# A change to a kernel

A Trainium2 kernel in raw Bass. Each change is traced through the code before it is run; then its result is given, and at the end why.

## The inputs

From the reference program:

~~~python
kernel_name = 'mk_gnn_resnorm_d2_gnn_r8_b397a4'
~~~

The reference program's inputs, by name, type and shape:

~~~text
x: float32 [2500, 256]
src: int32 [80000]
dst: int32 [80000]
edge_attr_64: float32 [80000, 64]
edge_type_8: int32 [80000]
L0_gnn_basis: float32 [4, 256, 256]
L0_gnn_comp: float32 [8, 4]
L0_gnn_loop_weight: float32 [256, 256]
L0_gnn_bias_param: float32 [256]
L1_gnn_W1: float32 [320, 256]
L1_gnn_b1: float32 [256]
L1_gnn_W2: float32 [256, 256]
L1_gnn_b2: float32 [256]
L1_gnn_Wg: float32 [320, 256]
L1_gnn_bg: float32 [256]
L1_gnn_gamma: float32 [256]
L1_gnn_beta: float32 [256]
~~~

## The kernel

This version passes the check below. Parts that the changes do not touch are left out, as marked.

~~~python
from contextlib import ExitStack
import concourse.bass as bass
from concourse import mybir
F32 = mybir.dt.float32
F32R = mybir.dt.float32r
I32 = mybir.dt.int32
ALU = mybir.AluOpType
ACT = mybir.ActivationFunctionType
# ... lines 9 to 14 stand in the diff
def build(nc, x, xT, src, dst, etype, edge_T, basis, comp, loop_w, bias0,
          W1, b1, W2, b2, Wg, bg, gamma, beta, out):
    N, D = x.shape
    G = src.shape[0]
    TILES = G * GROUP
    DE = edge_T.shape[0]
    NB, NR = basis.shape[0], comp.shape[0]
    C = D // P
    NT = N // NODE_TILE
    PAIRS = G // 2
    NWIN = 2 * -(-N // (2 * WIN))
    NPAD = NWIN * WIN
    KB = C * NB
    assert G % 2 == 1 and NT * NODE_TILE == N and NT % 2 == 0 and 2 * DE == P and KB == 8
    GE = GROUP * P
    h_table = nc.dram_tensor("node_table", [N, 2 * D], F32, kind="Internal").ap()
    x1_dram = nc.dram_tensor("x1_rows", [N, D], F32, kind="Internal").ap()
    ctx = ExitStack()
    with ctx:
        def sb(name, shape, dt=F32):
            return ctx.enter_context(nc.sbuf_tensor(name, shape, dt))
        def sem(name):
            return ctx.enter_context(nc.semaphore(name))
        bank = [ctx.enter_context(nc.psum_tensor(f"bank{i}", [P, 512], F32)) for i in range(8)]
        ident = sb("ident", [P, P])
        iota = sb("iota", [P, NPAD])
        ones_r = sb("ones_r", [64, P], F32R)
# ... lines 42 to 48 stand in the diff
        base_row = sb("base_row", [1, P], I32)
        span_f = sb("span_f", [1, 2])
        span_i = sb("span_i", [1, 2], I32)
        basis_sb = sb("basis_sb", [P, KB, D])
        loop_sb = sb("loop_sb", [P, C, D])
# ... lines 54 to 61 left out
        w2 = sb("w2", [P, C, D])
        w2_hi = sb("w2_hi", [P, C, D], F32R)
        w2_lo = sb("w2_lo", [P, C, D], F32R)
        b2_two = sb("b2_two", [64, D])
        b2_r = sb("b2_r", [64, D], F32R)
# ... lines 67 to 88 stand in the diff
            size = 1
            for n in shape:
                size *= n
            cuts.append(cuts[-1] + size)
            assert cuts[-1] <= 4 * GROUP * D
            return rows_flat[:, cuts[-2]:cuts[-1]]
        stage = cut(2, KB, NODE_TILE).rearrange("p (q k n) -> p q k n", q=2, k=KB)
        table_s = cut(2, 2 * D).rearrange("p (q n) -> p q n", q=2)
        y = cut(2, D).rearrange("p (q n) -> p q n", q=2)
        y2 = cut(2, D).rearrange("p (q n) -> p q n", q=2)
        x1_s = cut(2, D).rearrange("p (q n) -> p q n", q=2)
        x1T = cut(2, C, NODE_TILE).rearrange("p (q c n) -> p q c n", q=2, c=C)
        xT_s = sb("xT_s", [P, 2, C, NODE_TILE])
        x_s = sb("x_s", [P, 2, D])
        stats = sb("stats", [P, 2, 6])
        mv = sb("mv", [P, 2, 2])
        std = sb("std", [P, 2, 1])
        rstd = sb("rstd", [P, 2, 1])
        eps = sb("eps", [P, 1])
        ident_set, iota_set, consts = sem("ident_set"), sem("iota_set"), sem("consts")
        edges_in, weights_in, b2_in = sem("edges_in"), sem("weights_in"), sem("b2_in")
        pool_zeroed, floats_ready, iota_ready = sem("pool_zeroed"), sem("floats_ready"), sem("iota_ready")
        ext_ready, ext_turned, ext2_ready, span_ready, wide_ready, plan_wide, widest_ready, plan_ready = (
# ... lines 112 to 119 stand in the diff
        hot0_ready, whot_ready, sum0_ready, sum0_added, layer0_summed = (
            sem("hot0_ready"), sem("whot_ready"), sem("sum0_ready"), sem("sum0_added"), sem("layer0_summed"))
        node_in = [sem(f"node_in{q}") for q in range(2)]
        staged, mixed, mix_used, y_ready, stats_ready, var_ready, std_ready, rstd_ready = (
            sem("staged"), sem("mixed"), sem("mix_used"), sem("y_ready"), sem("stats_ready"), sem("var_ready"),
            sem("std_ready"), sem("rstd_ready"))
        x1_ready, x1_turned, x1T_ready = sem("x1_ready"), sem("x1_turned"), sem("x1T_ready")
        table_mm, table_ready = sem("table_mm"), sem("table_ready")
        x1_out, table_out = [sem(f"x1_out{q}") for q in range(2)], [sem(f"table_out{q}") for q in range(2)]
# ... lines 129 to 141 stand in the diff
            sem(f"f_{s}") for s in ("sum", "stats", "var", "std", "rstd", "norm", "scaled", "shifted", "res"))
        out_ready, passed = sem("out_ready"), sem("passed")
# ... lines 144 to 156 stand in the diff
            with eng.Fori(1, NT // 2 - 1) as i:
                step(0, 2 * i, i)
                step(1, 2 * i + 1, i)
# ... lines 160 to 176 stand in the diff
                return None
            return 2 * i + (k - lag) // GROUP, ((k - lag) // GROUP) % 2
        def settle(eng):
            eng.sem_inc(passed, 1)
        def nodes(n):
            return bass.ds(n * NODE_TILE, NODE_TILE)
# ... lines 183 to 197 stand in the diff
            def node_tile(q, n, i):
                sp.wait_ge(x1_ready, n + 1)
                sp.dma_start(x1_dram[nodes(n), :], x1_s[0:NODE_TILE, q, :]).then_inc(x1_out[q], 16)
                if not (static(n) and n >= NT - 2):
                    sp.wait_ge(mixed, n + 1)
                    sp.wait_ge(mix_used, n + 1)
                    load_nodes(q, n + 2)
                sp.wait_ge(table_ready, n + 1)
                sp.dma_start(h_table[nodes(n), :], table_s[0:NODE_TILE, q, :]).then_inc(table_out[q], 16)
            load_nodes(0, 0)
            load_nodes(1, 1)
# ... lines 209 to 224 stand in the diff
                sp.dma_start(x_s[0:NODE_TILE, q, :], x1_dram[nodes(n), :]).then_inc(x1_in[q], 16)
            def out_tile(q, n, i):
                sp.wait_ge(out_ready, n + 1)
                sp.dma_start(out[nodes(n), :], x1_s[0:NODE_TILE, q, :]).then_inc(out_done[q], 16)
                if not (static(n) and n >= NT - 2):
                    load_x1(q, n + 2)
            sp.wait_ge(mix_used, NT)
            load_x1(0, 0)
            load_x1(1, 1)
            node_pairs(sp, out_tile)
            for q in range(2):
                sp.wait_ge(out_done[q], 16 * (NT // 2))
# ... lines 237 to 270 stand in the diff
                return v.rearrange("(o n) -> o n", o=1).to_broadcast([P, n])
            for to, at in [
                (basis_sb[:, 0:NB, :], basis[:, 0:P, :].rearrange("b p n -> p b n")),
                (basis_sb[:, NB:KB, :], basis[:, P:D, :].rearrange("b p n -> p b n")),
# ... lines 275 to 298 left out
            def node_tile(q, n, i):
                act.wait_ge(var_ready, n + 1)
                act.activation(std[0:NODE_TILE, q, :], mv[0:NODE_TILE, q, 1:2], ACT.Sqrt,
                               bias=eps[0:NODE_TILE, 0:1]).then_inc(std_ready, 1)
# ... lines 303 to 308 left out
                act.activation(x1T[:, q, :, :].rearrange("p c n -> p (c n)"), bank[2 + q][:, 0:C * NODE_TILE],
                               ACT.Copy).then_inc(x1T_ready, 1)
# ... lines 311 to 313 left out
            def split_hi(g, q, i):
                act.wait_ge(edge_in[q], 32 * (i + 1))
                if not (static(g) and g < 2):
# ... lines 317 to 336 stand in the diff
            def out_tile(q, n, i):
                for h in range(2):
                    act.wait_ge(f_var, 2 * n + 1 + h)
                    act.activation(std[0:NODE_TILE, q, :], mv[0:NODE_TILE, q, 1:2], ACT.Sqrt,
                                   bias=eps[0:NODE_TILE, 0:1]).then_inc(f_std, 1)
# ... lines 342 to 348 left out
        def _(pe):
            pe.wait_ge(ident_set, 1)
            pe.wait_ge(ext_ready, 2)
            for s in range(2):
                pe.transpose(bank[s][0:G, 0:P], ext[:, s, 0:G], ident[:, :]).then_inc(ext_turned, 1)
            pe.wait_ge(wide_ready, 2)
            for s in range(2):
# ... lines 356 to 379 stand in the diff
                    if first:
                        for w in range(2):
                            step(q, w, w, True)
                    with pe.Fori(1 if first else 0, windows // 2 - 1) as w:
                        for v in range(2):
# ... lines 385 to 391 stand in the diff
                layer0(NWIN)
            pe.wait_ge(weights_in, 16 * 15)
            def mix(q, n, i):
# ... lines 395 to 401 left out
                for c in range(C):
                    last = pe.matmul(bank[q][0:NODE_TILE, 0:D], xT_s[:, q, c, :], loop_sb[:, c, :],
                                     start=False, stop=(c == C - 1))
                last.then_inc(mixed, 1)
            def node_tile(q, n, i):
# ... lines 407 to 411 left out
                for c in range(C):
                    last = pe.transpose(bank[2 + q][:, c * NODE_TILE:(c + 1) * NODE_TILE],
                                        x1_s[0:NODE_TILE, q, c * P:(c + 1) * P], ident[0:NODE_TILE, 0:NODE_TILE])
                last.then_inc(x1_turned, 1)
# ... lines 416 to 418 left out
                for c in range(C):
                    last = pe.matmul(bank[4 + q][0:NODE_TILE, :], x1T[:, q, c, :], wx[:, c, :],
                                     start=(c == 0), stop=(c == C - 1))
                last.then_inc(table_mm, 1)
            mix(0, 0, 0)
# ... lines 424 to 448 stand in the diff
                        for c in range(C):
# ... lines 450 to 457 stand in the diff
                        to = bank[4 + two][:, 0:D]
# ... lines 459 to 484 stand in the diff
            with pe.Else():
                layer1(NWIN)
            def out_tile(q, n, i):
                pe.wait_ge(sum_staged, n + 1)
                if not (static(n) and n < 2):
                    pe.wait_ge(f_sum, n - 1)
                for c in range(C):
                    last = pe.transpose(bank[2 + q][0:NODE_TILE, c * P:(c + 1) * P], stage[:, q, c, :], ident[:, :])
                last.then_inc(sum_turned, 1)
            node_pairs(pe, out_tile)
        @block.vector
        def _(dve):
            dve.memset(zero[:, :], 0.0).then_inc(consts, 1)
            dve.memset(b2_two[:, :], 0.0).then_inc(consts, 1)
# ... lines 499 to 506 stand in the diff
            dve.tensor_reduce(ext[:, 0, 0:G], by_group, AX.X, ALU.min).then_inc(ext_ready, 1)
            dve.tensor_reduce(ext[:, 1, 0:G], by_group, AX.X, ALU.max).then_inc(ext_ready, 1)
            dve.wait_ge(ext_turned, 2)
            dve.tensor_reduce(ext2[0:G, 0:1], bank[0][0:G, 0:P], AX.X, ALU.min).then_inc(ext2_ready, 1)
            dve.tensor_reduce(ext2[0:G, 1:2], bank[1][0:G, 0:P], AX.X, ALU.max).then_inc(ext2_ready, 1)
            dve.wait_ge(ext2_ready, 2)
            dve.tensor_tensor(ext2[0:G, 2:3], ext2[0:G, 1:2], ext2[0:G, 0:1], ALU.subtract).then_inc(span_ready, 1)
            dve.wait_ge(span_ready, 1)
            dve.tensor_copy(ext_wide[0:G, 0, :], ext2[0:G, 0:1].to_broadcast([G, P])).then_inc(wide_ready, 1)
            dve.tensor_copy(ext_wide[0:G, 1, :], ext2[0:G, 2:3].to_broadcast([G, P])).then_inc(wide_ready, 1)
            dve.wait_ge(plan_wide, 2)
            dve.tensor_copy(base_row[0:1, 0:G], bank[2][0:1, 0:G]).then_inc(plan_ready, 1)
            dve.tensor_reduce(span_f[0:1, 0:1], bank[3][0:1, 0:G], AX.X, ALU.max).then_inc(widest_ready, 1)
# ... lines 520 to 526 stand in the diff
            widest = dve.value_load(span_i[0:1, 0:1], min_val=0, max_val=N)
            dve.wait_ge(sums_zero, KB + C)
# ... lines 529 to 538 stand in the diff
            def layer0(windows):
                def comp_of_edges(q, g):
                    dve.tensor_tensor(
                        type_hot[:, :, :],
                        typ_f[:, bass.ds(g * GROUP, GROUP)].rearrange("p (j o) -> p j o", o=1).to_broadcast([P, GROUP, NR]),
                        iota[:, 0:NR].rearrange("p (o r) -> p o r", o=1).to_broadcast([P, GROUP, NR]),
                        ALU.is_equal).then_inc(type_hot_ready, 1)
                    dve.wait_ge(type_hot_ready, g + 1)
                    shape = [P, GROUP, NB, NR]
                    dve.tensor_tensor(
                        comp_prod[:, :, :, :],
                        type_hot[:, :, :].rearrange("p j (o r) -> p j o r", o=1).to_broadcast(shape),
                        comp_T[:, :, :].rearrange("p (o b) r -> p o b r", o=1).to_broadcast(shape),
                        ALU.mult).then_inc(comp_prod_ready, 1)
                    dve.wait_ge(comp_prod_ready, g + 1)
# ... lines 554 to 560 stand in the diff
                    shape = [P, GROUP, NB, WIN]
                    dve.tensor_tensor(
                        whot[:, slot, :, :, :],
                        hot[:, slot, :, :].rearrange("p j (o w) -> p j o w", o=1).to_broadcast(shape),
                        comp_e[:, q, :, :].rearrange("p j (b o) -> p j b o", o=1).to_broadcast(shape),
                        ALU.mult).then_inc(whot_ready, 1)
                def add(slot, s, base):
                    dve.wait_ge(sum0_ready, s + 1)
                    if not (static(s) and s == 0):
                        dve.wait_ge(sum0_added, s)
                    to = sumT0[:, :, bass.ds(base, WIN)]
                    dve.tensor_tensor(to, to, bank[6 + slot][:, 0:KB * WIN].rearrange("p (k w) -> p k w", k=KB),
                                      ALU.add).then_inc(sum0_added, 1)
                def release_rows():
# ... lines 575 to 604 stand in the diff
                layer0(1)
            with dve.Else():
                layer0(NWIN)
# ... lines 608 to 610 left out
            dve.tensor_copy(w2_hi[:, :, :], w2[:, :, :]).then_inc(w_hi, 1)
            dve.tensor_copy(b2_r[:, :], b2_two[:, :]).then_inc(w_hi, 1)
            dve.wait_ge(w_hi, 3)
            dve.tensor_tensor(we_lo[:, :], we[:, :], we_hi[:, :].bitcast(F32), ALU.subtract).then_inc(split_w, 2)
            dve.tensor_tensor(w2_lo[:, :, :], w2[:, :, :], w2_hi[:, :, :].bitcast(F32), ALU.subtract).then_inc(split_w, 2)
            dve.tensor_tensor(b2_r[32:33, :], b2_two[32:33, :], b2_r[32:33, :].bitcast(F32),
                              ALU.subtract).then_inc(split_w, 2)
# ... lines 618 to 637 left out
            def node_tile(q, n, i):
# ... lines 639 to 647 left out
                dve.tensor_tensor(table_s[0:T, q, :], bank[4 + q][0:T, :], bx_bc[0:T, :], ALU.add).then_inc(table_ready, 1)
            mixed_rows(0, 0, 0)
            node_pairs(dve, node_tile)
            def split_lo(g, q):
                dve.wait_ge(edge_hi, g + 1)
                dve.tensor_tensor(edge_r[DE:P, q, :], edge_f[DE:P, q, :], edge_r[DE:P, q, :].bitcast(F32),
                                  ALU.subtract).then_inc(edge_split, 1)
            def layer1(windows):
                split_lo(0, 0)
# ... lines 657 to 712 stand in the diff
            with dve.If(widest < WIN):
                layer1(1)
            with dve.Else():
                layer1(NWIN)
            def out_tile(q, n, i):
                dve.wait_ge(sum_turned, n + 1)
                dve.wait_ge(x1_in[q], 16 * (i + 1))
                dve.tensor_tensor(y[0:T, q, :], bank[2 + q][0:T, 0:D], x_s[0:T, q, :], ALU.add).then_inc(f_sum, 1)
# ... lines 721 to 739 left out
def kernel(x, src, dst, edge_attr_64, edge_type_8, L0_gnn_basis, L0_gnn_comp, L0_gnn_loop_weight,
# ... lines 741 to 746 left out
    N, D = x.shape
# ... lines 748 to 755 left out
        "dst": laid(np.asarray(dst).reshape(tiles, P).T),
        "etype": laid(np.asarray(edge_type_8).reshape(tiles, P).T),
# ... lines 758 to 770 left out
~~~

## The check

Each version is built for the chip and then run in the instruction-level simulator with its race detector on. The run must end, and the outputs must be finite and agree with the reference within bounds. A version can fail by a data race, a semaphore race, a deadlock, NaN or inf, wrong values, a read of memory that it has not written, or a refusal by the build. The simulator fills memory that was never written with NaN and refuses most reads of bytes that still belong to an earlier tile. The race detector takes semaphore waits and drains, with what follows from them, as order. Queue order serves between TensorE's matmuls and transposes, except in the row-tile case below; on another engine it does not order a compute instruction's write after an earlier compute instruction's read, whatever the distance. It also counts as data races, when nothing orders them, two engines on one PSUM bank and 32-partition quadrant, reads included; two matmuls from different row tiles of one tiling mode into one bank and quadrant; and two Pool instructions in which different Q7 cores both read or both write the same 16 partitions, the cores being counted from each operand's start partition. A wait on an engine's compute instruction covers its earlier compute instructions. Most reads of SBUF or PSUM bytes last written under another tensor's name are refused, padding included.

## Change 1, to the kernel above

~~~diff
--- before.py
+++ after.py
@@ -9,6 +9,7 @@
 AX = mybir.AxisListType
 P = 128
 GROUP = 5
+RING0 = 4
 WIN = 32
 NODE_TILE = 125
 EPS = 1e-5
@@ -42,7 +43,7 @@
         zero = sb("zero", [P, 1])
         dst_f = sb("dst_f", [P, TILES])
         typ_f = sb("typ_f", [P, TILES])
-        src_slot = sb("src_slot", [P, 2, GROUP], I32)
+        src_slot = sb("src_slot", [P, RING0, GROUP], I32)
         ext = sb("ext", [P, 2, P])
         ext2 = sb("ext2", [P, 4])
         ext_wide = sb("ext_wide", [P, 2, P])
@@ -67,22 +68,29 @@
         gamma_bc = sb("gamma_bc", [P, D])
         beta_bc = sb("beta_bc", [P, D])
         rows = sb("rows", [P, 2 * GROUP, 2 * D])
-        sumT0 = sb("sumT0", [P, KB, NPAD])
         sumT1 = sb("sumT1", [P, C, NPAD])
-        type_hot = sb("type_hot", [P, GROUP, NR])
-        comp_prod = sb("comp_prod", [P, GROUP, NB, NR])
-        comp_e = sb("comp_e", [P, 2, GROUP, NB])
         hot = sb("hot", [P, 2, GROUP, WIN])
-        whot = sb("whot", [P, 2, GROUP, NB, WIN])
+        hot_r = sb("hot_r", [P, 2, GROUP, WIN], F32R)
+        ctx0 = ExitStack()
+        with ctx0:
+            def sb0(name, shape, dt=F32):
+                return ctx0.enter_context(nc.sbuf_tensor(name, shape, dt))
+            sumT0 = sb0("sumT0", [P, KB, NPAD])
+            iota_i = sb0("iota_i", [P, NPAD], I32)
+            dst_i = sb0("dst_i", [P, TILES], I32)
+            typ_i = sb0("typ_i", [P, TILES], I32)
+            type_hot = sb0("type_hot", [P, GROUP, NR])
+            comp_prod = sb0("comp_prod", [P, GROUP, NB, NR])
+            comp_e = sb0("comp_e", [P, 2, GROUP, NB])
+            whot = sb0("whot", [P, 2, GROUP, NB, WIN])
         edge_f = sb("edge_f", [P, 2, GE])
         edge_r = sb("edge_r", [P, 2, GE], F32R)
-        h_hi = sb("h_hi", [P, 2, D], F32R)
-        h_lo = sb("h_lo", [P, 2, D], F32R)
-        msg = sb("msg", [P, 2 * GROUP, D])
-        iota_i = msg[:, :, :].rearrange("p t n -> p (t n)").bitcast(I32)
-        edge_words = edge_f[:, :, :].rearrange("p q n -> p (q n)").bitcast(I32)
-        dst_i, typ_i = edge_words[:, 0:TILES], edge_words[:, TILES:2 * TILES]
-        assert NPAD == 2 * GROUP * D and 2 * TILES <= 2 * GE
+        h_hi = sb("h_hi", [P, GROUP, D], F32R)
+        h_lo = sb("h_lo", [P, GROUP, D], F32R)
+        msg = sb("msg", [P, GROUP, D])
+        msg_hi = sb("msg_hi", [P, 2 * GROUP, D], F32R)
+        msg_lo = sb("msg_lo", [P, 2 * GROUP, D], F32R)
+        sum_rows = sb("sum_rows", [WIN, D])
         rows_flat = rows[:, :, :].rearrange("p t n -> p (t n)")
         cuts = [0]
         def cut(*shape):
@@ -112,8 +120,8 @@
             sem("ext_ready"), sem("ext_turned"), sem("ext2_ready"), sem("span_ready"), sem("wide_ready"),
             sem("plan_wide"), sem("widest_ready"), sem("plan_ready"))
         sums_zero, comp_turned, split_w, w_hi = sem("sums_zero"), sem("comp_turned"), sem("split_w"), sem("w_hi")
-        src0_in = [sem(f"src0_in{q}") for q in range(2)]
-        x_in = [sem(f"x_in{q}") for q in range(2)]
+        src0_in = [sem(f"src0_in{q}") for q in range(RING0)]
+        x_in = [sem(f"x_in{q}") for q in range(RING0)]
         x_used = sem("x_used")
         type_hot_ready, comp_prod_ready, comp_e_ready = (
             sem("type_hot_ready"), sem("comp_prod_ready"), sem("comp_e_ready"))
@@ -129,13 +137,15 @@
         src1_in = [sem(f"src1_in{q}") for q in range(2)]
         edge_in = [sem(f"edge_in{q}") for q in range(2)]
         edge_hi, edge_split = sem("edge_hi"), sem("edge_split")
-        row_in = [sem(f"row_in{q}") for q in range(2)]
+        row_in = [sem(f"row_in{q}") for q in range(2 * GROUP)]
         z_ready, pre_ready, gate_ready, turned = (
             sem("z_ready"), sem("pre_ready"), sem("gate_ready"), sem("turned"))
         hi_ready, lo_ready, core_ready, msg_ready = (
             sem("hi_ready"), sem("lo_ready"), sem("core_ready"), sem("msg_ready"))
-        hot1_ready, sum1_ready, sum1_added, layer1_summed = (
-            sem("hot1_ready"), sem("sum1_ready"), sem("sum1_added"), sem("layer1_summed"))
+        msg_hi_ready, msg_lo_ready = sem("msg_hi_ready"), sem("msg_lo_ready")
+        hot1_ready, sum1_ready, sum1_kept, sum1_turned, sum1_added, layer1_summed = (
+            sem("hot1_ready"), sem("sum1_ready"), sem("sum1_kept"), sem("sum1_turned"), sem("sum1_added"),
+            sem("layer1_summed"))
         x1_in = [sem(f"x1_in{q}") for q in range(2)]
         sum_staged, sum_turned = sem("sum_staged"), sem("sum_turned")
         f_sum, f_stats, f_var, f_std, f_rstd, f_norm, f_scaled, f_shifted, f_res = (
@@ -144,13 +154,14 @@
         out_done = [sem(f"out_done{q}") for q in range(2)]
         def static(v):
             return isinstance(v, int)
-        def pairs(eng, step):
-            step(0, 0, 0)
-            step(1, 1, 0)
-            with eng.Fori(1, PAIRS) as i:
-                step(0, 2 * i, i)
-                step(1, 2 * i + 1, i)
-            step(0, G - 1, PAIRS)
+        def rounds(eng, ring, step):
+            for q in range(ring):
+                step(q, q, 0)
+            with eng.Fori(1, G // ring) as i:
+                for q in range(ring):
+                    step(q, ring * i + q, i)
+            for q in range(G % ring):
+                step(q, G - G % ring + q, G // ring)
         def node_pairs(eng, step):
             step(0, 0, 0)
             step(1, 1, 0)
@@ -160,17 +171,18 @@
             step(0, NT - 2, NT // 2 - 1)
             step(1, NT - 1, NT // 2 - 1)
         def ticks(eng, tick):
-            for k in range(2 * GROUP):
-                tick(k, 0)
-            with eng.Fori(1, PAIRS) as i:
+            for i in range(2):
                 for k in range(2 * GROUP):
                     tick(k, i)
-            for k in range(2 * GROUP):
+            with eng.Fori(2, PAIRS) as i:
+                for k in range(2 * GROUP):
+                    tick(k, i)
+            for k in range(3 * GROUP):
                 tick(k, PAIRS)
         def tile_at(k, i, lag):
             if static(i) and not 0 <= 2 * GROUP * i + k - lag < TILES:
                 return None
-            return 2 * GROUP * i + (k - lag), (k - lag) % (2 * GROUP), (k - lag) % 2
+            return 2 * GROUP * i + (k - lag), (k - lag) % (2 * GROUP), (k - lag) % GROUP, (k - lag) % 2
         def group_at(k, i, lag):
             at = tile_at(k, i, lag)
             if at is None or (k - lag) % GROUP:
@@ -183,15 +195,15 @@
         block = ctx.enter_context(nc.Block())
         @block.sync
         def _(sp):
-            sp.dma_start(dst_i, dst).then_inc(edges_in, 16)
-            sp.dma_start(typ_i, etype).then_inc(edges_in, 16)
+            sp.dma_start(dst_i[:, :], dst).then_inc(edges_in, 16)
+            sp.dma_start(typ_i[:, :], etype).then_inc(edges_in, 16)
             sp.dma_start(comp_bc[:, :],
                          comp.rearrange("(o r) b -> o (r b)", o=1).to_broadcast([P, NR * NB])).then_inc(edges_in, 16)
             def load_src0(q, g, i):
-                if not (static(g) and g < 2):
+                if not (static(g) and g < RING0):
                     sp.wait_ge(x_in[q], 16 * GROUP * i)
                 sp.dma_start(src_slot[:, q, :], src[g, :, :]).then_inc(src0_in[q], 16)
-            pairs(sp, load_src0)
+            rounds(sp, RING0, load_src0)
             def load_nodes(q, n):
                 sp.dma_start(xT_s[:, q, :, :], xT[:, :, nodes(n)]).then_inc(node_in[q], 16)
                 sp.dma_start(x_s[0:NODE_TILE, q, :], x[nodes(n), :]).then_inc(node_in[q], 16)
@@ -209,16 +221,15 @@
             node_pairs(sp, node_tile)
             def load_edges(q, g, i):
                 if not (static(g) and g < 2):
-                    sp.wait_ge(row_in[q], 16 * GROUP * i)
+                    for j in range(GROUP):
+                        sp.wait_ge(row_in[q * GROUP + j], 16 * i)
                 sp.dma_start(src_slot[:, q, :], src[g, :, :]).then_inc(src1_in[q], 16)
                 if not (static(g) and g < 2):
                     sp.wait_ge(edge_split, g - 1)
                 for half in range(2):
                     sp.dma_start(edge_f[half * DE:(half + 1) * DE, q, :],
                                  edge_T[:, bass.ds(g * GE, GE)]).then_inc(edge_in[q], 16)
-            sp.wait_ge(x_in[0], 16 * GROUP * (PAIRS + 1))
-            sp.wait_ge(x_in[1], 16 * GROUP * PAIRS)
-            pairs(sp, load_edges)
+            rounds(sp, 2, load_edges)
             for q in range(2):
                 sp.wait_ge(x1_out[q], 16 * (NT // 2))
             def load_x1(q, n):
@@ -237,34 +248,47 @@
         @block.gpsimd
         def _(pool):
             pool.memset(ident[:, :], 0.0).then_inc(pool_zeroed, 1)
-            pool.iota(iota_i, [[1, NPAD]], base=0, channel_multiplier=0).then_inc(iota_set, 1)
+            pool.iota(iota_i[:, :], [[1, NPAD]], base=0, channel_multiplier=0).then_inc(iota_set, 1)
             pool.wait_ge(pool_zeroed, 1)
             pool.affine_select(out=ident[:, :], in_=ident[:, :], compare_op=ALU.not_equal, fill=1.0,
                                base=0, pattern=[[-1, P]], channel_multiplier=1).then_inc(ident_set, 1)
+            x_slots = rows[:, :, :].rearrange("p t (h n) -> p (t h) n", h=2)
             def gather_x(q, g, i):
                 pool.wait_ge(src0_in[q], 16 * (i + 1))
-                if not (static(g) and g < 2):
-                    pool.wait_ge(x_used, g - 1)
-                settle(pool)
+                if not (static(g) and g < RING0):
+                    pool.wait_ge(x_used, g - (RING0 - 1))
+                    settle(pool)
                 for j in range(GROUP):
                     pool.indirect_dma_start(
-                        out=rows[:, q * GROUP + j, 0:D], out_offset=None, in_=x,
+                        out=x_slots[:, q * GROUP + j, :], out_offset=None, in_=x,
                         in_offset=bass.IndirectOffsetOnAxis(ap=src_slot[:, q, j:j + 1], axis=0)).then_inc(x_in[q], 16)
-            pairs(pool, gather_x)
-            def gather_rows(q, g, i):
-                pool.wait_ge(src1_in[q], 16 * (i + 1))
-                if not (static(g) and g < 2):
-                    pool.wait_ge(msg_ready, GROUP * (g - 1))
-                settle(pool)
-                for j in range(GROUP):
-                    pool.indirect_dma_start(
-                        out=rows[:, q * GROUP + j, :], out_offset=None, in_=h_table,
-                        in_offset=bass.IndirectOffsetOnAxis(ap=src_slot[:, q, j:j + 1], axis=0)).then_inc(row_in[q], 16)
+            rounds(pool, RING0, gather_x)
             for q in range(2):
                 pool.wait_ge(table_out[q], 16 * (NT // 2))
                 pool.wait_ge(x1_out[q], 16 * (NT // 2))
-            pool.wait_ge(x_used, G)
-            pairs(pool, gather_rows)
+            def gather_row(k, i, lag):
+                t, ten, five, _ = tile_at(k, i, lag)
+                if at := group_at(k, i, lag):
+                    pool.wait_ge(src1_in[at[1]], 16 * (i + (k - lag) // (2 * GROUP) + 1))
+                    settle(pool)
+                if not (static(t) and t < 2 * GROUP):
+                    pool.wait_ge(msg_ready, t - (2 * GROUP - 1))
+                    settle(pool)
+                pool.indirect_dma_start(
+                    out=rows[:, ten, :], out_offset=None, in_=h_table,
+                    in_offset=bass.IndirectOffsetOnAxis(ap=src_slot[:, ten // GROUP, five:five + 1], axis=0)
+                ).then_inc(row_in[ten], 16)
+            def tick(k, i):
+                if tile_at(k, i, -GROUP):
+                    gather_row(k, i, -GROUP)
+                if at := tile_at(k, i, 6):
+                    t, ten, five, _ = at
+                    pool.wait_ge(msg_hi_ready, t + 1)
+                    pool.tensor_tensor(msg_lo[:, ten, :], msg[:, five, :], msg_hi[:, ten, :].bitcast(F32),
+                                       ALU.subtract).then_inc(msg_lo_ready, 1)
+            for t in range(GROUP):
+                gather_row(t, 0, 0)
+            ticks(pool, tick)
         @block.scalar
         def _(act):
             def row(v, n):
@@ -317,20 +341,47 @@
                     act.wait_ge(z_ready, GROUP * (g - 1))
                 act.activation(edge_r[:, q, :], edge_f[:, q, :], ACT.Copy).then_inc(edge_hi, 1)
             split_hi(0, 0, 0)
-            def tick(k, i):
-                if at := group_at(k, i, -3):
-                    split_hi(*at, i + (k + 3) // (2 * GROUP))
-                if at := tile_at(k, i, 0):
-                    t, ten, two = at
-                    act.wait_ge(pre_ready, t + 1)
-                    act.activation(rows[:, ten, D:2 * D], rows[:, ten, D:2 * D], ACT.Sigmoid).then_inc(gate_ready, 1)
-                if at := tile_at(k, i, 1):
-                    t, ten, two = at
-                    act.wait_ge(turned, t + 1)
-                    if not (static(t) and t < 2):
-                        act.wait_ge(core_ready, t - 1)
-                    act.activation(h_hi[:, two, :], bank[2 + two][:, 0:D], ACT.Relu).then_inc(hi_ready, 1)
-            ticks(act, tick)
+            widest = act.value_load(span_i[0:1, 0:1], min_val=0, max_val=N)
+            def layer1(windows):
+                def keep(s):
+                    act.wait_ge(sum1_ready, s + 1)
+                    if not (static(s) and s == 0):
+                        act.wait_ge(sum1_turned, s)
+                    act.activation(sum_rows[:, :], bank[6][0:WIN, 0:D], ACT.Copy).then_inc(sum1_kept, 1)
+                def tick(k, i):
+                    if at := group_at(k, i, -3):
+                        split_hi(*at, i + (k + 3) // (2 * GROUP))
+                    if at := tile_at(k, i, 1):
+                        t, ten, _, _ = at
+                        act.wait_ge(pre_ready, t + 1)
+                        act.activation(rows[:, ten, D:2 * D], rows[:, ten, D:2 * D], ACT.Sigmoid).then_inc(gate_ready, 1)
+                    if at := tile_at(k, i, 5):
+                        t, ten, five, _ = at
+                        if (at := group_at(k, i, 5)) and not (static(at[0]) and at[0] < 2):
+                            act.wait_ge(sum1_ready, (at[0] - 1) * windows)
+                        act.wait_ge(msg_ready, t + 1)
+                        act.activation(msg_hi[:, ten, :], msg[:, five, :], ACT.Copy).then_inc(msg_hi_ready, 1)
+                    if at := tile_at(k, i, 1):
+                        t, _, five, two = at
+                        act.wait_ge(turned, t + 1)
+                        if not (static(t) and t < GROUP):
+                            act.wait_ge(core_ready, t - (GROUP - 1))
+                        act.activation(h_hi[:, five, :], bank[2 + two][:, 0:D], ACT.Relu).then_inc(hi_ready, 1)
+                    if windows == 1:
+                        if at := group_at(k, i, 12):
+                            keep(at[0])
+                    elif at := group_at(k, i, 11):
+                        g, q = at
+                        settle(act)
+                        if static(g) and g == 0:
+                            keep(0)
+                        with act.Fori(1 if static(g) and g == 0 else 0, windows) as w:
+                            keep(g * windows + w)
+                ticks(act, tick)
+            with act.If(widest < WIN):
+                layer1(1)
+            with act.Else():
+                layer1(NWIN)
             act.wait_ge(layer1_summed, 1)
             def stage_sum1(q, n):
                 act.activation(stage[:, q, 0:C, :], sumT1[:, :, nodes(n)], ACT.Copy).then_inc(sum_staged, 1)
@@ -356,24 +407,23 @@
                 pe.matmul(bank[2 + s][:, 0:G], ext_wide[0:G, s, :], ident[0:G, 0:G]).then_inc(plan_wide, 1)
             pe.wait_ge(plan_ready, 2)
             widest = pe.value_load(span_i[0:1, 0:1], min_val=0, max_val=N)
-            def group_sums(rhs, lhs, to, width):
-                for c in range(C):
-                    for j in range(GROUP):
-                        last = pe.matmul(to[:, c * width:(c + 1) * width], lhs(j, c), rhs(j),
-                                         start=(j == 0), stop=(j == GROUP - 1))
-                return last
+            x_slots = rows[:, :, :].rearrange("p t (h n) -> p (t h) n", h=2)
             def layer0(windows):
                 def step(q, slot, s, first):
                     pe.wait_ge(whot_ready, s + 1)
                     if not first:
                         pe.wait_ge(sum0_added, s - 1)
-                    return group_sums(lambda j: whot[:, slot, j, :, :].rearrange("p b w -> p (b w)"),
-                                      lambda j, c: rows[:, q * GROUP + j, c * P:(c + 1) * P],
-                                      bank[6 + slot], NB * WIN).then_inc(sum0_ready, 1)
+                    for c in range(C):
+                        for j in range(GROUP):
+                            last = pe.matmul(bank[6 + slot][:, c * NB * WIN:(c + 1) * NB * WIN],
+                                             x_slots[:, q * GROUP + j, c * P:(c + 1) * P],
+                                             whot[:, slot, j, :, :].rearrange("p b w -> p (b w)"),
+                                             start=(j == 0), stop=(j == GROUP - 1))
+                    last.then_inc(sum0_ready, 1)
                 def group(q, g, i):
                     pe.wait_ge(x_in[q], 16 * GROUP * (i + 1))
                     if windows == 1:
-                        step(q, q, g, static(g) and g < 2)
+                        step(q, q % 2, g, static(g) and g < 2)
                         return
                     first = static(g) and g == 0
                     settle(pe)
@@ -385,7 +435,7 @@
                             step(q, v, g * windows + 2 * w + v, False)
                     step(q, 0, g * windows + windows - 2, False)
                     step(q, 1, g * windows + windows - 1, False)
-                pairs(pe, group)
+                rounds(pe, RING0, group)
             with pe.If(widest < WIN):
                 layer0(1)
             with pe.Else():
@@ -424,25 +474,36 @@
             node_pairs(pe, node_tile)
             pe.wait_ge(split_w, 6)
             def layer1(windows):
-                def step(q, slot, s, first):
+                def sums(q, slot, s):
                     pe.wait_ge(hot1_ready, s + 1)
-                    if not first:
-                        pe.wait_ge(sum1_added, s - 1)
-                    return group_sums(lambda j: hot[:, slot, j, :],
-                                      lambda j, c: msg[:, q * GROUP + j, c * P:(c + 1) * P],
-                                      bank[6 + slot], WIN).then_inc(sum1_ready, 1)
+                    if not (static(s) and s == 0):
+                        pe.wait_ge(sum1_kept, s)
+                    for j in range(GROUP):
+                        for part in (msg_hi, msg_lo):
+                            last = pe.matmul(bank[6][0:WIN, 0:D], hot_r[:, slot, j, :], part[:, q * GROUP + j, :],
+                                             start=(j == 0 and part is msg_hi),
+                                             stop=(j == GROUP - 1 and part is msg_lo))
+                    last.then_inc(sum1_ready, 1)
+                def turn(s):
+                    pe.wait_ge(sum1_kept, s + 1)
+                    if not (static(s) and s == 0):
+                        pe.wait_ge(sum1_added, s)
+                    for c in range(C):
+                        last = pe.transpose(bank[7][:, c * WIN:(c + 1) * WIN], sum_rows[:, c * P:(c + 1) * P],
+                                            ident[0:WIN, 0:WIN])
+                    last.then_inc(sum1_turned, 1)
                 def tick(k, i):
                     if at := tile_at(k, i, 0):
-                        t, ten, two = at
+                        t, ten, five, two = at
                         if at := group_at(k, i, 0):
                             pe.wait_ge(edge_split, at[0] + 1)
                         if not (static(t) and t < 2):
                             pe.wait_ge(pre_ready, t - 1)
-                        lhs = edge_r[:, ten // GROUP, (ten % GROUP) * P:(ten % GROUP + 1) * P]
+                        lhs = edge_r[:, ten // GROUP, five * P:(five + 1) * P]
                         pe.matmul(bank[two][:, :], lhs, we_hi[:, :], start=True, stop=False)
                         pe.matmul(bank[two][:, :], lhs, we_lo[:, :], start=False, stop=True).then_inc(z_ready, 1)
                     if at := tile_at(k, i, 1):
-                        t, ten, two = at
+                        t, ten, _, two = at
                         pe.wait_ge(pre_ready, t + 1)
                         if not (static(t) and t < 2):
                             pe.wait_ge(lo_ready, t - 1)
@@ -450,8 +511,8 @@
                             last = pe.transpose(bank[2 + two][:, c * P:(c + 1) * P],
                                                 rows[:, ten, c * P:(c + 1) * P], ident[:, :])
                         last.then_inc(turned, 1)
-                    if at := tile_at(k, i, 2):
-                        t, ten, two = at
+                    if at := tile_at(k, i, 3):
+                        t, _, five, two = at
                         pe.wait_ge(lo_ready, t + 1)
                         if not (static(t) and t < 2):
                             pe.wait_ge(msg_ready, t - 1)
@@ -459,26 +520,29 @@
                         pe.matmul(to, ones_r[:, :], b2_r[:, :], start=True, stop=False)
                         for c in range(C):
                             part = slice(c * P, (c + 1) * P)
-                            pe.matmul(to, h_hi[:, two, part], w2_hi[:, c, :], start=False, stop=False)
-                            pe.matmul(to, h_hi[:, two, part], w2_lo[:, c, :], start=False, stop=False)
-                            last = pe.matmul(to, h_lo[:, two, part], w2_hi[:, c, :], start=False, stop=(c == C - 1))
+                            pe.matmul(to, h_hi[:, five, part], w2_hi[:, c, :], start=False, stop=False)
+                            pe.matmul(to, h_hi[:, five, part], w2_lo[:, c, :], start=False, stop=False)
+                            last = pe.matmul(to, h_lo[:, five, part], w2_hi[:, c, :], start=False, stop=(c == C - 1))
                         last.then_inc(core_ready, 1)
-                    if at := group_at(k, i, 8):
+                    if at := group_at(k, i, 11):
                         g, q = at
-                        pe.wait_ge(msg_ready, GROUP * (g + 1))
+                        pe.wait_ge(msg_lo_ready, GROUP * (g + 1))
                         if windows == 1:
-                            step(q, q, g, static(g) and g < 2)
+                            sums(q, q, g)
                         else:
+                            settle(pe)
                             first = static(g) and g == 0
-                            settle(pe)
                             if first:
-                                for w in range(2):
-                                    step(q, w, w, True)
-                            with pe.Fori(1 if first else 0, windows // 2 - 1) as w:
+                                sums(q, 0, 0)
+                                turn(0)
+                                sums(q, 1, 1)
+                                turn(1)
+                            with pe.Fori(1 if first else 0, windows // 2) as w:
                                 for v in range(2):
-                                    step(q, v, g * windows + 2 * w + v, False)
-                            step(q, 0, g * windows + windows - 2, False)
-                            step(q, 1, g * windows + windows - 1, False)
+                                    sums(q, v, g * windows + 2 * w + v)
+                                    turn(g * windows + 2 * w + v)
+                    if windows == 1 and (at := group_at(k, i, 13)):
+                        turn(at[0])
                 ticks(pe, tick)
             with pe.If(widest < WIN):
                 layer1(1)
@@ -499,8 +563,8 @@
             dve.memset(ones_r[:, :].bitcast(F32), 1.0).then_inc(consts, 1)
             dve.memset(eps[:, :], EPS).then_inc(consts, 1)
             dve.wait_ge(edges_in, 48)
-            dve.tensor_copy(dst_f[:, :], dst_i).then_inc(floats_ready, 1)
-            dve.tensor_copy(typ_f[:, :], typ_i).then_inc(floats_ready, 1)
+            dve.tensor_copy(dst_f[:, :], dst_i[:, :]).then_inc(floats_ready, 1)
+            dve.tensor_copy(typ_f[:, :], typ_i[:, :]).then_inc(floats_ready, 1)
             dve.tensor_copy(comp_T[:, :, :], comp_bc[:, :].rearrange("p (r b) -> p b r", r=NR)).then_inc(comp_turned, 1)
             dve.wait_ge(floats_ready, 2)
             by_group = dst_f[:, :].rearrange("p (g j) -> p g j", j=GROUP)
@@ -520,7 +584,7 @@
             dve.wait_ge(widest_ready, 1)
             dve.tensor_copy(span_i[0:1, 0:1], span_f[0:1, 0:1]).then_inc(plan_ready, 1)
             dve.wait_ge(iota_set, 1)
-            dve.tensor_copy(iota[:, :], iota_i).then_inc(iota_ready, 1)
+            dve.tensor_copy(iota[:, :], iota_i[:, :]).then_inc(iota_ready, 1)
             dve.wait_ge(iota_ready, 1)
             dve.wait_ge(comp_turned, 1)
             dve.wait_ge(plan_ready, 2)
@@ -529,10 +593,10 @@
             def base_of(g):
                 at = base_row[0:1, g:g + 1] if static(g) else base_row[0:1, bass.ds(g, 1)]
                 return dve.value_load(at, min_val=0, max_val=NPAD - WIN)
-            def make_hot(slot, g, base, ready):
+            def make_hot(to, g, base, ready):
                 shape = [P, GROUP, WIN]
                 return dve.tensor_tensor(
-                    hot[:, slot, :, :],
+                    to,
                     dst_f[:, bass.ds(g * GROUP, GROUP)].rearrange("p (j o) -> p j o", o=1).to_broadcast(shape),
                     iota[:, bass.ds(base, WIN)].rearrange("p (o w) -> p o w", o=1).to_broadcast(shape),
                     ALU.is_equal).then_inc(ready, 1)
@@ -554,7 +618,7 @@
                     dve.tensor_reduce(comp_e[:, q, :, :], comp_prod[:, :, :, :], AX.X, ALU.add).then_inc(comp_e_ready, 1)
                     dve.wait_ge(comp_e_ready, g + 1)
                 def weigh(q, slot, g, s, base, first):
-                    make_hot(slot, g, base, hot0_ready)
+                    make_hot(hot[:, slot, :, :], g, base, hot0_ready)
                     dve.wait_ge(hot0_ready, s + 1)
                     if not first:
                         dve.wait_ge(sum0_ready, s - 1)
@@ -575,30 +639,30 @@
                     dve.sem_inc(x_used, 1)
                 if windows == 1:
                     def group(q, g, i):
-                        comp_of_edges(q, g)
-                        weigh(q, q, g, g, base_of(g), static(g) and g < 2)
+                        comp_of_edges(q % 2, g)
+                        weigh(q % 2, q % 2, g, g, base_of(g), static(g) and g < 2)
                         if not (static(g) and g == 0):
-                            add(1 - q, g - 1, base_of(g - 1))
+                            add(1 - q % 2, g - 1, base_of(g - 1))
                             release_rows()
-                    pairs(dve, group)
-                    add(0, G - 1, base_of(G - 1))
+                    rounds(dve, RING0, group)
+                    add((G - 1) % 2, G - 1, base_of(G - 1))
                     release_rows()
                 else:
                     def group(q, g, i):
-                        comp_of_edges(q, g)
+                        comp_of_edges(q % 2, g)
                         settle(dve)
                         first = static(g) and g == 0
                         if first:
                             for w in range(2):
-                                weigh(q, w, g, w, w * WIN, True)
+                                weigh(0, w, g, w, w * WIN, True)
                                 add(w, w, w * WIN)
                         with dve.Fori(1 if first else 0, windows // 2) as w:
                             for v in range(2):
                                 s = g * windows + 2 * w + v
-                                weigh(q, v, g, s, (2 * w + v) * WIN, False)
+                                weigh(q % 2, v, g, s, (2 * w + v) * WIN, False)
                                 add(v, s, (2 * w + v) * WIN)
                         release_rows()
-                    pairs(dve, group)
+                    rounds(dve, RING0, group)
                 dve.wait_ge(sum0_added, G * windows)
                 dve.sem_inc(layer0_summed, 1)
             with dve.If(widest < WIN):
@@ -657,56 +721,55 @@
                 def hot1(slot, g, s, base, first):
                     if not first:
                         dve.wait_ge(sum1_ready, s - 1)
-                    make_hot(slot, g, base, hot1_ready)
-                def add(slot, s, base):
-                    dve.wait_ge(sum1_ready, s + 1)
+                    make_hot(hot_r[:, slot, :, :], g, base, hot1_ready)
+                def add(s, base):
+                    dve.wait_ge(sum1_turned, s + 1)
                     if not (static(s) and s == 0):
                         dve.wait_ge(sum1_added, s)
                     to = sumT1[:, :, bass.ds(base, WIN)]
-                    dve.tensor_tensor(to, to, bank[6 + slot][:, 0:C * WIN].rearrange("p (c w) -> p c w", c=C),
+                    dve.tensor_tensor(to, to, bank[7][:, 0:C * WIN].rearrange("p (c w) -> p c w", c=C),
                                       ALU.add).then_inc(sum1_added, 1)
                 def tick(k, i):
                     if at := group_at(k, i, -2):
                         split_lo(*at)
                     if at := tile_at(k, i, 0):
-                        t, ten, two = at
-                        if at := group_at(k, i, 0):
-                            dve.wait_ge(row_in[at[1]], 16 * GROUP * (i + 1))
+                        t, ten, _, two = at
+                        dve.wait_ge(row_in[ten], 16 * (i + 1))
                         dve.wait_ge(z_ready, t + 1)
                         dve.tensor_tensor(rows[:, ten, :], bank[two][:, :], rows[:, ten, :], ALU.add).then_inc(pre_ready, 1)
-                    if at := tile_at(k, i, 1):
-                        t, ten, two = at
+                    if at := tile_at(k, i, 2):
+                        t, _, five, two = at
                         dve.wait_ge(hi_ready, t + 1)
-                        dve.scalar_tensor_tensor(out=h_lo[:, two, :], in0=bank[2 + two][:, 0:D], scalar=0.0,
-                                                 in1=h_hi[:, two, :].bitcast(F32), op0=ALU.max,
+                        dve.scalar_tensor_tensor(out=h_lo[:, five, :], in0=bank[2 + two][:, 0:D], scalar=0.0,
+                                                 in1=h_hi[:, five, :].bitcast(F32), op0=ALU.max,
                                                  op1=ALU.subtract).then_inc(lo_ready, 1)
-                    if at := tile_at(k, i, 2):
-                        t, ten, two = at
-                        if (at := group_at(k, i, 2)) and not (static(at[0]) and at[0] < 2):
-                            dve.wait_ge(sum1_ready, (at[0] - 1) * windows)
+                    if at := tile_at(k, i, 4):
+                        t, ten, five, two = at
+                        if not (static(t) and t < GROUP):
+                            dve.wait_ge(msg_lo_ready, t - (GROUP - 1))
                         dve.wait_ge(gate_ready, t + 1)
                         dve.wait_ge(core_ready, t + 1)
-                        dve.tensor_tensor(msg[:, ten, :], rows[:, ten, D:2 * D], bank[4 + two][:, 0:D],
+                        dve.tensor_tensor(msg[:, five, :], rows[:, ten, D:2 * D], bank[4 + two][:, 0:D],
                                           ALU.mult).then_inc(msg_ready, 1)
                     if windows == 1:
-                        if at := group_at(k, i, 7):
+                        if at := group_at(k, i, 10):
                             g, q = at
                             hot1(q, g, g, base_of(g), static(g) and g < 2)
-                        if at := group_at(k, i, 9):
-                            g, q = at
-                            add(q, g, base_of(g))
-                    elif at := group_at(k, i, 8):
+                        if at := group_at(k, i, 14):
+                            add(at[0], base_of(at[0]))
+                    elif at := group_at(k, i, 11):
                         g, q = at
+                        settle(dve)
                         first = static(g) and g == 0
                         if first:
                             for w in range(2):
                                 hot1(w, g, w, w * WIN, True)
-                                add(w, w, w * WIN)
+                                add(w, w * WIN)
                         with dve.Fori(1 if first else 0, windows // 2) as w:
                             for v in range(2):
                                 s = g * windows + 2 * w + v
                                 hot1(v, g, s, (2 * w + v) * WIN, False)
-                                add(v, s, (2 * w + v) * WIN)
+                                add(s, (2 * w + v) * WIN)
                 ticks(dve, tick)
                 dve.wait_ge(sum1_added, G * windows)
                 dve.sem_inc(layer1_summed, 1)
~~~

### Trace

1. Hunks in diff order.
 - `RING0 = 4`; `src_slot` grows to four slots.
 - `sumT0`, `iota_i`, `dst_i`, `typ_i`, `type_hot`, `comp_prod`, `comp_e`, `whot` move into `ctx0`, which closes before `edge_f` and everything allocated later. `hot_r`, `msg_hi`, `msg_lo`, `sum_rows` are new; `h_hi`, `h_lo` get five slots and `msg` falls to five.
 - `src0_in`, `x_in` become four; `row_in` becomes ten; `msg_hi_ready`, `msg_lo_ready`, `sum1_kept`, `sum1_turned` are new.
 - `pairs` becomes `rounds`; `ticks` gets two static trips and a 15-tick tail; `tile_at` returns four values.
 - SP: `load_src0` over four slots; `load_edges` waits on five `row_in`; two `x_in` waits go.
 - Pool: `gather_x` into `x_slots`; rows gathered tile by tile; Pool computes `msg_lo`; the wait `x_used >= G` goes.
 - ACT: If/Else on `widest`, `msg_hi`, `keep` from bank 6 into `sum_rows`.
 - PE: layer 0 over `x_slots`; layer 1 sums in bank 6, turned into bank 7.
 - DVE: later lags, `hot_r`, `add` from bank 7.

2. Sizes. The old assert `NPAD == 2 * GROUP * D` gives NPAD = 10·D. The output `bank[4 + q][0:NODE_TILE, :]` is 512 wide and holds 2·D values, so D = 256, C = 2, NB = 4 and NPAD = 2560. `sumT0` is 8·2560·4 = 81,920 bytes per partition, and it is the first tensor of `ctx0`.

3. What lands on the bytes freed by `ctx0`? Bytes from its start: `edge_f` 0–5120, `edge_r` to 10,240, `h_hi` to 15,360, `h_lo` to 20,480, `msg` to 25,600, `msg_hi` to 35,840, `msg_lo` to 46,080, `sum_rows` (1024 bytes, reserved on all partitions) to 47,104. The diff stops there, but the allocations do not: `xT_s = sb("xT_s", [P, 2, C, NODE_TILE])` follows with 2000 bytes, `x_s = sb("x_s", [P, 2, D])` with 2048, then `stats`, `mv`, `std`, `rstd`, `eps`. They run to about 51.3 KB, inside `sumT0`. The release must really return space for the change to mean anything: the printed tensors were already near the limit, and `ctx0` plus the new buffers would add some 39 KB without reuse. With ordinary stack release the overlap holds.

4. Are the layer 1 buffers safe there? `load_edges` comes after `node_pairs(sp, node_tile)`, whose last trip waits `table_ready >= NT`. That follows the last table matmul, hence the last mix and every read of the staged sums. `edge_f` over `sumT0` is therefore ordered. The removed `x_in` waits are covered too: PE waits on every `x_in` count before its layer 0 matmuls, and `layer0_summed` and the node phase come after. This part closes on the `table_ready` wait.

5. Are `xT_s` and `x_s` equally late? SP issues `rounds(sp, RING0, load_src0)` and then at once `load_nodes(0, 0)` and `load_nodes(1, 1)`, which write `xT_s[:, q, :, :]` and `x_s[0:NODE_TILE, q, :]`. No wait on `layer0_summed` or `sum0_added` stands between them. SP's last wait is `x_in[q] >= 16 * GROUP * i` in `load_src0`, for the group four before the last that uses its slot.
 With G = 25 as an example, group 24 waits for the gather of group 20, and that gather waited for `x_used >= 17`. So the adds of groups 0 to 15 are ordered before the loads, while the last add of group 16 and those of groups 17 to 24 have no such order.

6. Do those adds touch the same bytes? `to = sumT0[:, :, bass.ds(base, WIN)]` reads and writes all eight k planes of a window. Offset 47,104 is plane 4 (starts at 40,960), column 1536. `xT_s` covers columns 1536 to about 2036 and `x_s` about 2036 to 2548. In the wide branch every group adds to all 80 windows, so the late groups hit both. In the one-window branch `base_of(g)` picks the window; the per-group spans suggest destinations in order, so the last groups would reach the high columns where `x_s` lies. The DMA writes and the DVE adds are unordered. After that, staging `sumT0` also reads bytes last written as `x_s`.

7. Does `eps` suffer as well? `dve.memset(eps[:, :], EPS)` runs near the start. The zeroing of `sumT0`, counted by `sums_zero`, is in lines left out, so its engine and its order against this memset are not shown. Either the two writes race, or one overwrites the other. ACT later reads `bias=eps[0:NODE_TILE, 0:1]` in the node phase, after layer 0 has used `sumT0`; if zeroing came second those bytes carry the other name. This is a second consequence of the same overlap.

8. Layer 0 ring. `gather_x` for group g waits `x_used >= g - 3`, meaning groups up to g−4 are released, the former owner of slot g mod 4. `release_rows` follows an add that waited on `sum0_ready`, a PE completion. It closes.

9. Layer 1 counts. `gather_row` for tile 10 waits `msg_ready >= 1`, the last read of rows slot 0. `msg` slot 0 is rewritten for tile 5 after `msg_lo_ready >= 1`, so Pool's read is over. `h_hi` at tile 5 waits `core_ready >= 1`. `msg_hi` for group 2 waits `sum1_ready >= windows`, which covers group 0. All close.

10. Window chain with windows == 1: DVE makes `hot_r` at lag 10, PE sums at 11 after `msg_lo_ready >= 5(g+1)` (Pool reaches the group's fifth tile at lag 10), ACT keeps at 12, PE turns at 13, DVE adds at 14. The tail of 15 ticks reaches lag 14 of the last group (k = 14). Bank 6 is held by `sum1_kept`, bank 7 by `sum1_added`. Neither deadlock nor bank conflict shows. `hot_r`, `msg_hi`, `msg_lo` are SBUF F32R operands with a 32 by 256 output in bank 6, and Pool touches SBUF only, as the Trainium skill requires.

11. Weighing. The layer 1 rework holds. The fault is the lifetime of `ctx0`: node buffers allocated after its close lie on `sumT0`, while SP prefetches node tiles 0 and 1 in layer 0. The Trainium skill says engines run in parallel and meet only through semaphores, and no semaphore orders `load_nodes` after the last adds. The unordered pair comes ahead of any wrong sum. A refused read of renamed bytes is the runner-up, should the simulator meet it before the detector reports. The forecast is a data race.

Verdict before the run: it fails with a data race (chance of passing: 7 in 100).

### Result

The version read memory that it had not written, or went out of bounds.

~~~text
RuntimeError: Attempt to read data for sbuf tensor sumT0 (id: 40) accessed memory that's potentially conflicting with
  - x_s (line 36, 
~~~

## Trying a fix

Steps 3, 5 and 6 found this: the message, cut after "line 36,", refuses a read of `sumT0` (id 40) over bytes of `x_s`. `x_s`, `xT_s` and, by step 7, `eps` need space outside `ctx0`, allocated before it opens; the small statistics tensors move with them.

~~~diff
--- before.py
+++ after.py
@@ -72,4 +72,11 @@
         hot = sb("hot", [P, 2, GROUP, WIN])
         hot_r = sb("hot_r", [P, 2, GROUP, WIN], F32R)
+        xT_s = sb("xT_s", [P, 2, C, NODE_TILE])
+        x_s = sb("x_s", [P, 2, D])
+        stats = sb("stats", [P, 2, 6])
+        mv = sb("mv", [P, 2, 2])
+        std = sb("std", [P, 2, 1])
+        rstd = sb("rstd", [P, 2, 1])
+        eps = sb("eps", [P, 1])
         ctx0 = ExitStack()
         with ctx0:
@@ -107,11 +114,4 @@
         x1_s = cut(2, D).rearrange("p (q n) -> p q n", q=2)
         x1T = cut(2, C, NODE_TILE).rearrange("p (q c n) -> p q c n", q=2, c=C)
-        xT_s = sb("xT_s", [P, 2, C, NODE_TILE])
-        x_s = sb("x_s", [P, 2, D])
-        stats = sb("stats", [P, 2, 6])
-        mv = sb("mv", [P, 2, 2])
-        std = sb("std", [P, 2, 1])
-        rstd = sb("rstd", [P, 2, 1])
-        eps = sb("eps", [P, 1])
         ident_set, iota_set, consts = sem("ident_set"), sem("iota_set"), sem("consts")
         edges_in, weights_in, b2_in = sem("edges_in"), sem("weights_in"), sem("b2_in")
~~~

Only `edge_f` through `sum_rows`, 47,104 bytes, then reuse `sumT0`, and all of them are first written behind the `table_ready` chain. The peak while `ctx0` is open grows by about 4.2 KB; with left-out allocations estimated, it likely stays near 204 KB of about 213 KB. The remaining risk is a fault in layer 1, which the first failure may have hidden, but its counts appear to close. Chance of passing: 83 in 100.

The patched version passed the check.

The run confirms that giving the node buffers and `eps` their own bytes removes the refusal, and that the space suffices; the patched version was not run on a chip. The patch cures the fault and adds no wait. It gives up only the reuse of `sumT0` bytes by these seven tensors, 4,132 bytes per partition before any padding; the try's total of 204 KB rests partly on left-out allocations. `eps` was not tested apart from the buffers.

## Why change 1 failed

The rule is the check's: most reads of bytes last written under another tensor's name are refused, this read of `sumT0` included. Before the change `sumT0` came from `ctx`, which stays open, so no later tensor took its bytes and the early node loads were harmless. Results on a chip would be harmed: node data and sums would overwrite each other (not run on one).

The trace in hindsight. Steps 3, 5 and 6 reached the cause; step 11 chose the wrong class. "The unordered pair comes ahead of any wrong sum" compared the race with wrong values, and the refused read was made runner-up without a check of which report comes first.

`sumT0` stays in use after the loads are issued, so even a load ordered by chance leaves a later read to refuse. The unordered write that step 5 found is real in the code, but no run reported it.

Step 10 traced only `windows == 1`; the window chain of layer 1's wide branch went unvisited. The failing run stopped at `sumT0` and could not bear out step 11's "The layer 1 rework holds". The patched version leaves that rework as it was and passes, which supports the claim for the branch that the check's input takes. Step 7's second consequence, `eps` on `sumT0`, is gone from the patched version, but no run showed it alone.

To carry over. When a tensor moves into a scope that closes early, lay every later allocation over its bytes, unchanged ones too, and find the first write of each against the old tensor's last read. If the old tensor is still read afterwards, weigh the refused read along with the race.
